# A change to a kernel

A Trainium2 kernel in Tile for eight cores. Each change is traced through the code before it is run; then its result is given, and at the end why.

## The inputs

From the reference program:

~~~python
kernel_name = 'mk_sandwich_d1_jaxref_r4_6669b2'
~~~

The reference program's inputs, by name, type and shape, before any split over the cores:

~~~text
L0_attn_x: bfloat16 [8, 512, 256]
L0_attn_w_q: bfloat16 [256, 1024]
L0_attn_w_kv: bfloat16 [256, 2048]
L0_attn_w_out: bfloat16 [1024, 256]
L0_attn_b_out: bfloat16 [256]
L0_attn_scale: bfloat16 [1, 16, 1, 1]
L0_ffn_w1_w: bfloat16 [1024, 256]
L0_ffn_w1_s: bfloat16 [1024]
L0_ffn_w2_w: bfloat16 [1024, 256]
L0_ffn_w2_s: bfloat16 [1024]
L0_ffn_h1_w: bfloat16 [1024, 1024]
L0_ffn_h1_s: bfloat16 [1024]
L0_ffn_h2_w: bfloat16 [1024, 1024]
L0_ffn_h2_s: bfloat16 [1024]
L0_ffn_w3_w: bfloat16 [256, 1024]
L0_ffn_w3_s: bfloat16 [256]
~~~

## The kernel

This version passes the check below.

~~~python
import concourse.bass as bass
from concourse import mybir
from concourse.masks import make_identity
AF = mybir.ActivationFunctionType
ALU = mybir.AluOpType
BF = mybir.dt.bfloat16
F32 = mybir.dt.float32
SHARD = ("core_a", "core_b", "hbm")
ALL = [list(range(8))]
PSUM = bass.MemoryType.PSUM
def input_shard_spec():
    return {
        "L0_attn_x": (SHARD, None, None),
        "L0_ffn_w1_w": (SHARD, None),
        "L0_ffn_w2_w": (SHARD, None),
        "L0_ffn_h1_w": (SHARD, None),
        "L0_ffn_h2_w": (SHARD, None),
        "L0_ffn_w3_w": (None, SHARD),
    }
def kernel(tc, ins, outs):
    nc = tc.nc
    I = {k.replace("L0_", ""): v[tuple(slice(None) for _ in v.shape)] for k, v in ins.items()}
    out = outs[0]
    from contextlib import ExitStack
    with ExitStack() as ctx:
        cst = ctx.enter_context(tc.tile_pool(name="cst", bufs=1))
        x_sb = cst.tile([128, 4, 256], BF, name="x_sb")
        nc.sync.dma_start(out=x_sb[:], in_=I["attn_x"][0].rearrange("(t p) d -> p t d", p=128))
        wq = cst.tile([128, 2, 1024], BF, name="wq")
        wk = cst.tile([128, 2, 1024], BF, name="wk")
        wv = cst.tile([128, 2, 1024], BF, name="wv")
        wq_d = I["attn_w_q"].rearrange("(k p) n -> p k n", p=128)
        wkv_d = I["attn_w_kv"].rearrange("(k p) n -> p k n", p=128)
        nc.sync.dma_start(out=wq[:, :, 0:512], in_=wq_d[:, :, 0:512])
        nc.sync.dma_start(out=wk[:, :, 0:512], in_=wkv_d[:, :, 0:512])
        raw12 = cst.tile([128, 512], BF, name="raw12")
        rawh1 = cst.tile([128, 1024], BF, name="rawh1")
        rawh2 = cst.tile([128, 1024], BF, name="rawh2")
        raw3 = cst.tile([128, 2, 128], BF, name="raw3")
        nc.scalar.dma_start(out=raw12[:, 0:256], in_=I["ffn_w1_w"])
        nc.scalar.dma_start(out=raw12[:, 256:512], in_=I["ffn_w2_w"])
        nc.scalar.dma_start(out=rawh1[:], in_=I["ffn_h1_w"])
        scl = cst.tile([128, 16], BF, name="scl")
        nc.gpsimd.dma_start(out=scl[:], in_=I["attn_scale"].rearrange("a h b c -> (a b c) h").to_broadcast([128, 16]))
        srow = cst.tile([34, 128], BF, name="srow")
        for n, nm in enumerate(("w1_s", "w2_s", "h1_s", "h2_s")):
            nc.gpsimd.dma_start(out=srow[n * 8:n * 8 + 8, :], in_=I["ffn_" + nm].rearrange("(a p) -> a p", p=128))
        nc.gpsimd.dma_start(out=srow[32:34, :], in_=I["ffn_w3_s"].rearrange("(a p) -> a p", p=128))
        nc.sync.dma_start(out=wv[:, :, 0:512], in_=wkv_d[:, :, 1024:1536])
        nc.sync.dma_start(out=wv[:, :, 512:1024], in_=wkv_d[:, :, 1536:2048])
        nc.sync.dma_start(out=rawh2[:], in_=I["ffn_h2_w"])
        nc.sync.dma_start(out=raw3[:], in_=I["ffn_w3_w"].rearrange("(a p) i -> p a i", p=128))
        nc.sync.dma_start(out=wq[:, :, 512:1024], in_=wq_d[:, :, 512:1024])
        nc.sync.dma_start(out=wk[:, :, 512:1024], in_=wkv_d[:, :, 512:1024])
        wo = cst.tile([128, 8, 256], BF, name="wo")
        nc.sync.dma_start(out=wo[:], in_=I["attn_w_out"].rearrange("(k p) n -> p k n", p=128))
        bo = cst.tile([128, 256], BF, name="bo")
        nc.gpsimd.memset(bo[:], 0.0)
        nc.sync.dma_start(out=bo[0:1, :], in_=I["attn_b_out"].rearrange("(a n) -> a n", a=1))
        ident = cst.tile([128, 128], BF, name="ident")
        make_identity(nc, ident[:])
        sel2 = cst.tile([128, 2], BF, name="sel2")
        nc.vector.memset(sel2[:], 0.0)
        nc.vector.memset(sel2[0:64, 0:1], 1.0)
        nc.vector.memset(sel2[64:128, 1:2], 1.0)
        ones1 = cst.tile([128, 128], BF, name="ones1")
        nc.vector.memset(ones1[:], 1.0)
        selT = cst.tile([128, 4, 128], BF, name="selT")
        for b in range(4):
            nc.vector.tensor_copy(out=selT[:, b, :].rearrange("p (h d) -> p h d", d=64), in_=ident[:, 2 * b:2 * b + 2].unsqueeze(2).to_broadcast([128, 2, 64]))
        rbs = [cst.tile([128, 4, 128], BF, name=f"rb{i}") for i in range(2)]
        for t in rbs:
            nc.gpsimd.memset(t[:], 0.0)
        nhalf = cst.tile([128, 4], F32, name="nhalf")
        nc.vector.memset(nhalf[:], -0.5)
        V = cst.tile([128, 4, 16, 65], BF, name="V")
        nc.vector.memset(V[:, :, :, 64:65], 1.0)
        nc.scalar.preload_act_table_set("natural_log_exp_and_others")
        G1 = cst.tile([128, 8, 512], BF, name="G1")
        G2 = cst.tile([128, 8, 1024], BF, name="G2")
        G3 = cst.tile([128, 8, 1280], BF, name="G3")
        qk = ctx.enter_context(tc.tile_pool(name="qk", bufs=1))
        wrk = ctx.enter_context(tc.tile_pool(name="wrk", bufs=2))
        sml = ctx.enter_context(tc.tile_pool(name="sml", bufs=4))
        def allgather(dst, src):
            with tc.collective(replica_groups=ALL, shared_outs=[dst[:]], sems=1) as cc:
                cc.remote_dma_broadcast_einops(dst[:], src[:], remote_sem=cc.sems[0], repeat="R p f -> S p R f")
                cc.wait_inc(cc.sems[0], 16, acquire=[dst[:]])
        OT = [qk.tile([128, 512], BF, name=f"OT{p}") for p in range(8)]
        with tc.tile_pool(name="ps", bufs=2, space=PSUM) as ps:
            mv = sml.tile([128, 4, 2], F32, name="mv")
            for t in range(4):
                st = sml.tile([128, 6], F32, name="st")
                nc.vector.bn_stats(out=st[:], in_=x_sb[:, t, :])
                nc.vector.bn_aggr(out=mv[:, t, :], in_=st[:])
            rs = sml.tile([128, 4], F32, name="rs")
            nc.vector.tensor_scalar(out=rs[:], in0=mv[:, :, 1], scalar1=1e-5, scalar2=None, op0=ALU.add)
            nc.scalar.activation(rs[:], rs[:], AF.Ln)
            nc.scalar.activation(rs[:], rs[:], AF.Exp, scale=-0.5)
            xn = wrk.tile([128, 4, 256], BF, name="xn", bufs=1)
            xnT = cst.tile([128, 2, 512], BF, name="xnT")
            for t in range(4):
                nc.vector.tensor_scalar(out=xn[:, t, :], in0=x_sb[:, t, :], scalar1=mv[:, t, 0:1], scalar2=rs[:, t:t + 1], op0=ALU.subtract, op1=ALU.mult)
            tp = ps.tile([128, 2, 512], BF, name="tpx", tag="pj")
            for t in range(4):
                for k in range(2):
                    nc.tensor.transpose(tp[:, k, t * 128:(t + 1) * 128], xn[:, t, k * 128:(k + 1) * 128], ident[:])
            nc.vector.tensor_copy(out=xnT[:], in_=tp[:])
            esc = cst.tile([128, 16], F32, name="esc")
            nc.scalar.activation(esc[:], scl[:], AF.Exp)
            nc.vector.tensor_scalar(out=esc[:], in0=esc[:], scalar1=1024.0, scalar2=None, op0=ALU.mult)
            qh, kh = [None] * 8, [None] * 8
            def group(g):
                raws = {}
                sqs = {}
                for a, w in ((0, wq), (1, wk)):
                    for pp in range(2):
                        p = 2 * g + pp
                        pt = ps.tile([128, 512], F32, name="pt", tag="pj")
                        for k in range(2):
                            nc.tensor.matmul(pt[:], lhsT=w[:, k, p * 128:(p + 1) * 128], rhs=xnT[:, k, :], start=(k == 0), stop=(k == 1))
                        raw = wrk.tile([128, 512], BF, name="raw", bufs=8)
                        nc.scalar.copy(raw[:], pt[:])
                        raws[a, pp] = raw
                        sq = wrk.tile([128, 512], BF, name="sq", bufs=4)
                        nc.gpsimd.tensor_tensor(out=sq[:], in0=raw[:], in1=raw[:], op=ALU.mult)
                        sqs[a, pp] = sq
                ss = ps.tile([128, 4, 8], F32, name="ss", tag="pj")
                for a in range(2):
                    for pp in range(2):
                        c = a * 4 + pp * 2
                        for t in range(4):
                            nc.tensor.matmul(ss[:, t, c:c + 2], lhsT=sqs[a, pp][:, t * 128:(t + 1) * 128], rhs=sel2[:], start=True, stop=True)
                sm = sml.tile([128, 4, 8], F32, name="sm")
                nc.vector.tensor_scalar(out=sm[:], in0=ss[:], scalar1=1e-24, scalar2=None, op0=ALU.max)
                nc.scalar.activation(sm[:], sm[:], AF.Ln, scale=float(2 ** 20))
                r = sml.tile([128, 4, 8], F32, name="r")
                nc.scalar.activation(r[:], sm[:], AF.Exp, scale=-0.5)
                rb = rbs[g % 2]
                e4 = esc[:, g * 4:(g + 1) * 4].unsqueeze(1).to_broadcast([128, 4, 4])
                nc.vector.tensor_tensor(out=rb[:, :, 0:4], in0=r[:, :, 0:4], in1=e4, op=ALU.mult)
                nc.vector.tensor_scalar(out=rb[:, :, 4:8], in0=r[:, :, 4:8], scalar1=1024.0, scalar2=None, op0=ALU.mult)
                tr = ps.tile([128, 512], BF, name="tr", tag="pj")
                for t in range(4):
                    nc.tensor.transpose(tr[:, t * 128:(t + 1) * 128], rb[:, t, :], ident[:])
                rT = sml.tile([128, 512], BF, name="rT", bufs=2)
                nc.vector.tensor_copy(out=rT[:], in_=tr[:])
                for pp in range(2):
                    for a, dst in ((0, qh), (1, kh)):
                        bc = ps.tile([128, 512], F32, name="bc", tag="pj")
                        nc.tensor.matmul(bc[:], lhsT=selT[:, a * 2 + pp, :], rhs=rT[:], start=True, stop=True)
                        d = qk.tile([128, 512], BF, name=f"h{a}_{2 * g + pp}")
                        nc.vector.tensor_tensor(out=d[:], in0=bc[:], in1=raws[a, pp][:], op=ALU.mult)
                        dst[2 * g + pp] = d
            def vproj(hh):
                for t in range(4):
                    pt = ps.tile([128, 512], F32, name="pt", tag="pj")
                    for k in range(2):
                        nc.tensor.matmul(pt[:], lhsT=xnT[:, k, t * 128:(t + 1) * 128], rhs=wv[:, k, hh * 512:(hh + 1) * 512], start=(k == 0), stop=(k == 1))
                    nc.vector.tensor_copy(out=V[:, t, hh * 8:(hh + 1) * 8, 0:64], in_=pt[:].rearrange("p (h d) -> p h d", d=64))
            def scores(p):
                PT = wrk.tile([128, 4, 2, 512], BF, name="PT")
                for j in range(4):
                    S = ps.tile([128, 2, 512], F32, name="S", tag="S")
                    for hh in range(2):
                        sl = slice(hh * 64, hh * 64 + 64)
                        nc.tensor.matmul(S[:, hh, :], lhsT=kh[p][sl, j * 128:(j + 1) * 128], rhs=qh[p][sl, :], start=True, stop=True)
                    nc.scalar.activation(PT[:, j, :, :], S[:], AF.Exp)
                return PT
            def av(p, PT):
                osb = wrk.tile([128, 4, 128], BF, name="osb")
                for hh in range(2):
                    O = ps.tile([128, 4, 65], F32, name="O", tag="O")
                    for t in range(4):
                        for j in range(4):
                            nc.tensor.matmul(O[:, t, :], lhsT=PT[:, j, hh, t * 128:(t + 1) * 128], rhs=V[:, j, 2 * p + hh, :], start=(j == 0), stop=(j == 3))
                    ri = sml.tile([128, 4, 1], F32, name="ri")
                    nc.vector.reciprocal(out=ri[:], in_=O[:, :, 64:65])
                    nc.vector.tensor_tensor(out=osb[:, :, hh * 64:hh * 64 + 64], in0=O[:, :, 0:64], in1=ri[:].to_broadcast([128, 4, 64]), op=ALU.mult)
                tp = ps.tile([128, 512], BF, name="tpo", tag="pj")
                for t in range(4):
                    nc.tensor.transpose(tp[:, t * 128:(t + 1) * 128], osb[:, t, :], ident[:])
                nc.vector.tensor_copy(out=OT[p][:], in_=tp[:])
            group(0)
            loc1 = cst.tile([128, 512], BF, name="loc1")
            loc2 = cst.tile([128, 1024], BF, name="loc2")
            loc3 = cst.tile([128, 1280], BF, name="loc3")
            scol = cst.tile([128, 34], F32, name="scol")
            def tblocks(dst, blocks):
                tw = ps.tile([128, 1024], BF, name="tw", tag="pj")
                n = len(blocks)
                for b, src in enumerate(blocks):
                    nc.tensor.transpose(tw[:, b * 128:(b + 1) * 128], src, ident[:])
                nc.vector.tensor_copy(out=dst, in_=tw[:, 0:n * 128])
            tblocks(loc1[:], [raw12[:, b * 128:(b + 1) * 128] for b in range(4)])
            allgather(G1, loc1)
            tblocks(loc2[:], [rawh1[:, b * 128:(b + 1) * 128] for b in range(8)])
            allgather(G2, loc2)
            ts = ps.tile([128, 34], BF, name="ts", tag="pj")
            nc.tensor.transpose(ts[:], srow[:], ident[0:34, 0:34])
            nc.vector.tensor_copy(out=scol[:], in_=ts[:])
            vproj(0)
            PT = scores(0)
            vproj(1)
            for a in range(2):
                nc.vector.tensor_scalar(out=raw3[:, a, :], in0=raw3[:, a, :], scalar1=scol[:, 32 + a:33 + a], scalar2=None, op0=ALU.mult)
            tblocks(loc3[:, 0:1024], [rawh2[:, b * 128:(b + 1) * 128] for b in range(8)])
            tblocks(loc3[:, 1024:1280], [raw3[:, a, :] for a in range(2)])
            allgather(G3, loc3)
            for p in range(8):
                if p < 7 and (p + 1) % 2 == 1:
                    nxt = scores(p + 1)
                    av(p, PT)
                    if p // 2 + 1 < 4:
                        group(p // 2 + 1)
                elif p < 7:
                    nxt = scores(p + 1)
                    av(p, PT)
                else:
                    av(p, PT)
                PT = nxt
        with tc.tile_pool(name="ps2", bufs=2, space=PSUM) as ps:
            x2 = cst.tile([128, 4, 256], F32, name="x2")
            xn2T = cst.tile([128, 2, 512], BF, name="xn2T")
            def ln_stats(src):
                st = sml.tile([128, 6], F32, name="st")
                m = sml.tile([128, 2], F32, name="m")
                nc.vector.bn_stats(out=st[:], in_=src)
                nc.vector.bn_aggr(out=m[:], in_=st[:])
                r = sml.tile([128, 1], F32, name="rst")
                nc.vector.tensor_scalar(out=r[:], in0=m[:, 1:2], scalar1=1e-5, scalar2=None, op0=ALU.add)
                nc.gpsimd.tensor_tensor(out=r[:], in0=r[:], in1=nhalf[:, 0:1], op=ALU.pow)
                return m, r
            def attn_out(t):
                y = ps.tile([128, 256], F32, name="y", tag="y")
                for p in range(8):
                    nc.tensor.matmul(y[:], lhsT=OT[p][:, t * 128:(t + 1) * 128], rhs=wo[:, p, :], start=(p == 0), stop=False)
                nc.tensor.matmul(y[:], lhsT=ones1[:], rhs=bo[:], start=False, stop=True)
                m, r = ln_stats(y[:])
                tmp = wrk.tile([128, 256], F32, name="tmp")
                nc.vector.tensor_scalar(out=tmp[:], in0=y[:], scalar1=m[:, 0:1], scalar2=r[:], op0=ALU.subtract, op1=ALU.mult)
                nc.vector.tensor_tensor(out=x2[:, t, :], in0=tmp[:], in1=x_sb[:, t, :], op=ALU.add)
                m, r = ln_stats(x2[:, t, :])
                xn = wrk.tile([128, 256], BF, name="xn2")
                nc.vector.tensor_scalar(out=xn[:], in0=x2[:, t, :], scalar1=m[:, 0:1], scalar2=r[:], op0=ALU.subtract, op1=ALU.mult)
                tp = ps.tile([128, 2, 128], BF, name="tp2", tag="y")
                for k in range(2):
                    nc.tensor.transpose(tp[:, k, :], xn[:, k * 128:(k + 1) * 128], ident[:])
                nc.scalar.copy(xn2T[:, :, t * 128:(t + 1) * 128], tp[:])
            h = [[[cst.tile([128, 256], BF, name=f"h{l}_{c}_{m}") for m in range(8)] for c in range(2)] for l in range(3)]
            def w12(c):
                cs = slice(c * 256, (c + 1) * 256)
                for m in range(8):
                    z1 = ps.tile([128, 256], F32, name="z1", tag="z")
                    z2 = ps.tile([128, 256], F32, name="z2", tag="z2")
                    for k in range(2):
                        nc.tensor.matmul(z1[:], lhsT=G1[:, m, k * 128:(k + 1) * 128], rhs=xn2T[:, k, cs], start=(k == 0), stop=(k == 1))
                    for k in range(2):
                        nc.tensor.matmul(z2[:], lhsT=G1[:, m, 256 + k * 128:256 + (k + 1) * 128], rhs=xn2T[:, k, cs], start=(k == 0), stop=(k == 1))
                    s = wrk.tile([128, 256], F32, name="s")
                    nc.scalar.activation(s[:], z1[:], AF.Silu, scale=scol[:, m:m + 1])
                    nc.vector.scalar_tensor_tensor(out=h[0][c][m][:], in0=z2[:], scalar=scol[:, 8 + m:9 + m], in1=s[:], op0=ALU.mult, op1=ALU.mult)
            def hid(l, c):
                G = G2 if l == 1 else G3
                for m in range(8):
                    z = ps.tile([128, 256], F32, name="z", tag="z")
                    for k in range(8):
                        nc.tensor.matmul(z[:], lhsT=G[:, m, k * 128:(k + 1) * 128], rhs=h[l - 1][c][k][:], start=(k == 0), stop=(k == 7))
                    col = 8 + l * 8 + m
                    nc.scalar.activation(h[l][c][m][:], z[:], AF.Gelu, scale=scol[:, col:col + 1])
            fin = cst.tile([128, 4, 256], BF, name="fin")
            EV = [cst.tile([128, 8, 512], BF, name=f"EV{c}") for c in range(2)]
            def last(c):
                for tt in range(2):
                    t = 2 * c + tt
                    y = ps.tile([128, 256], F32, name="y3", tag="y")
                    for k in range(8):
                        nc.tensor.matmul(y[:], lhsT=h[2][c][k][:, tt * 128:(tt + 1) * 128], rhs=G3[:, k, 1024:1280], start=(k == 0), stop=(k == 7))
                    m, r = ln_stats(y[:])
                    tmp = wrk.tile([128, 256], F32, name="tmp")
                    nc.vector.tensor_scalar(out=tmp[:], in0=y[:], scalar1=m[:, 0:1], scalar2=r[:], op0=ALU.subtract, op1=ALU.mult)
                    nc.vector.tensor_tensor(out=fin[:, t, :], in0=tmp[:], in1=x2[:, t, :], op=ALU.add)
                src = fin[:, 2 * c:2 * c + 2, :].rearrange("p t d -> p (t d)")
                with tc.collective(replica_groups=ALL, shared_outs=[EV[c][:]], sems=1) as cc:
                    cc.remote_dma_broadcast_einops(EV[c][:], src, remote_sem=cc.sems[0], repeat="R p f -> S p R f")
                    cc.wait_inc(cc.sems[0], 16, acquire=[EV[c][:]])
                for r in range(8):
                    eng = nc.sync if r % 2 == 0 else nc.scalar
                    eng.dma_start(out=out[r, c * 256:(c + 1) * 256, :].rearrange("(t p) d -> p t d", p=128), in_=EV[c][:, r, :].rearrange("p (t d) -> p t d", d=256))
            for t in range(4):
                attn_out(t)
            w12(0)
            w12(1)
            hid(1, 0)
            hid(1, 1)
            hid(2, 0)
            last(0)
            hid(2, 1)
            last(1)
~~~

## The check

Each version is built for the chip and then run in the instruction-level simulator with its race detector on. The run must end, and the outputs must be finite and agree with the reference within bounds. A version can fail by a data race, a semaphore race, a deadlock, NaN or inf, wrong values, a read of memory that it has not written, or a refusal by the build. The simulator fills memory that was never written with NaN and refuses most reads of bytes that still belong to an earlier tile. Tile gives a tile its slot at its first write; tiles of one tag take their slots in the order in which the code first writes them, while other ready work may be reordered; a deadlock over slots is found when the kernel is built.

## Change 1, to the kernel above

~~~diff
--- before.py
+++ after.py
@@ -65,235 +65,297 @@
         nc.vector.memset(sel2[64:128, 1:2], 1.0)
         ones1 = cst.tile([128, 128], BF, name="ones1")
         nc.vector.memset(ones1[:], 1.0)
+        warm = cst.tile([128, 512], BF, name="warm")
+        nc.vector.memset(warm[:], 0.0)
+        nhalf = cst.tile([128, 4], F32, name="nhalf")
+        nc.vector.memset(nhalf[:], -0.5)
         selT = cst.tile([128, 4, 128], BF, name="selT")
         for b in range(4):
             nc.vector.tensor_copy(out=selT[:, b, :].rearrange("p (h d) -> p h d", d=64), in_=ident[:, 2 * b:2 * b + 2].unsqueeze(2).to_broadcast([128, 2, 64]))
         rbs = [cst.tile([128, 4, 128], BF, name=f"rb{i}") for i in range(2)]
         for t in rbs:
             nc.gpsimd.memset(t[:], 0.0)
-        nhalf = cst.tile([128, 4], F32, name="nhalf")
-        nc.vector.memset(nhalf[:], -0.5)
         V = cst.tile([128, 4, 16, 65], BF, name="V")
-        nc.vector.memset(V[:, :, :, 64:65], 1.0)
+        nc.gpsimd.memset(V[:, :, :, 64:65], 1.0)
         nc.scalar.preload_act_table_set("natural_log_exp_and_others")
         G1 = cst.tile([128, 8, 512], BF, name="G1")
         G2 = cst.tile([128, 8, 1024], BF, name="G2")
         G3 = cst.tile([128, 8, 1280], BF, name="G3")
+        loc1 = cst.tile([128, 512], BF, name="loc1")
+        loc2 = cst.tile([128, 1024], BF, name="loc2")
+        loc3 = cst.tile([128, 1280], BF, name="loc3")
+        scol = cst.tile([128, 34], F32, name="scol")
+        hs1 = cst.tile([128, 8], F32, name="hs1")
+        s12 = cst.tile([128, 8], F32, name="s12")
         qk = ctx.enter_context(tc.tile_pool(name="qk", bufs=1))
         wrk = ctx.enter_context(tc.tile_pool(name="wrk", bufs=2))
         sml = ctx.enter_context(tc.tile_pool(name="sml", bufs=4))
+        ps = ctx.enter_context(tc.tile_pool(name="ps", bufs=2, space=PSUM))
+        def pj(shape, dt, name):
+            return ps.tile(shape, dt, name=name, tag="pj", bufs=3)
         def allgather(dst, src):
             with tc.collective(replica_groups=ALL, shared_outs=[dst[:]], sems=1) as cc:
-                cc.remote_dma_broadcast_einops(dst[:], src[:], remote_sem=cc.sems[0], repeat="R p f -> S p R f")
+                cc.remote_dma_broadcast_einops(dst[:], src, remote_sem=cc.sems[0], repeat="R p f -> S p R f")
                 cc.wait_inc(cc.sems[0], 16, acquire=[dst[:]])
-        OT = [qk.tile([128, 512], BF, name=f"OT{p}") for p in range(8)]
-        with tc.tile_pool(name="ps", bufs=2, space=PSUM) as ps:
-            mv = sml.tile([128, 4, 2], F32, name="mv")
-            for t in range(4):
+        OT = [[qk.tile([128, 256], BF, name=f"OT{c}_{p}") for p in range(8)] for c in range(2)]
+        for i in range(6):
+            wps = ps.tile([128, 512], F32, name="wps", tag="O", bufs=1)
+            for _ in range(2):
+                nc.tensor.matmul(wps[:], lhsT=ones1[:], rhs=warm[:], start=True, stop=True)
+        mv = cst.tile([128, 4, 2], F32, name="mv")
+        xn = cst.tile([128, 4, 256], BF, name="xn")
+        xnT = cst.tile([128, 2, 512], BF, name="xnT")
+        for c in range(2):
+            for t in (2 * c, 2 * c + 1):
                 st = sml.tile([128, 6], F32, name="st")
                 nc.vector.bn_stats(out=st[:], in_=x_sb[:, t, :])
                 nc.vector.bn_aggr(out=mv[:, t, :], in_=st[:])
-            rs = sml.tile([128, 4], F32, name="rs")
-            nc.vector.tensor_scalar(out=rs[:], in0=mv[:, :, 1], scalar1=1e-5, scalar2=None, op0=ALU.add)
-            nc.scalar.activation(rs[:], rs[:], AF.Ln)
-            nc.scalar.activation(rs[:], rs[:], AF.Exp, scale=-0.5)
-            xn = wrk.tile([128, 4, 256], BF, name="xn", bufs=1)
-            xnT = cst.tile([128, 2, 512], BF, name="xnT")
+            for t in (2 * c, 2 * c + 1):
+                nc.vector.tensor_scalar(out=xn[:, t, :], in0=x_sb[:, t, :], scalar1=mv[:, t, 0:1], scalar2=None, op0=ALU.subtract)
+            tp = pj([128, 2, 256], BF, "tpx")
+            for t in range(2):
+                for k in range(2):
+                    nc.tensor.transpose(tp[:, k, t * 128:(t + 1) * 128], xn[:, 2 * c + t, k * 128:(k + 1) * 128], ident[:])
+            nc.scalar.copy(xnT[:, :, c * 256:(c + 1) * 256], tp[:])
+        var = cst.tile([128, 4, 1], F32, name="var")
+        nc.vector.tensor_scalar(out=var[:], in0=mv[:, :, 1:2], scalar1=1e-5, scalar2=None, op0=ALU.add)
+        irs2 = cst.tile([128, 4, 1], F32, name="irs2")
+        nc.vector.reciprocal(out=irs2[:], in_=var[:])
+        rs = cst.tile([128, 4, 1], F32, name="rs")
+        nc.scalar.activation(rs[:], var[:], AF.Ln)
+        nc.scalar.activation(rs[:], rs[:], AF.Exp, scale=-0.5)
+        esc = cst.tile([128, 16], F32, name="esc")
+        nc.scalar.activation(esc[:], scl[:], AF.Exp)
+        rsk = cst.tile([128, 4, 1], F32, name="rsk")
+        nc.vector.tensor_scalar(out=rsk[:], in0=rs[:], scalar1=1024.0, scalar2=None, op0=ALU.mult)
+        rse = cst.tile([128, 4, 16], F32, name="rse")
+        nc.vector.tensor_tensor(out=rse[:], in0=rsk[:].to_broadcast([128, 4, 16]), in1=esc[:].unsqueeze(1).to_broadcast([128, 4, 16]), op=ALU.mult)
+        raws, sqs, rTs = {}, {}, {}
+        qh, kh = [None] * 8, [None] * 8
+        def A(g):
+            for pp in range(2):
+                for a, w in ((0, wq), (1, wk)):
+                    p = 2 * g + pp
+                    pt = pj([128, 512], F32, "pt")
+                    for k in range(2):
+                        nc.tensor.matmul(pt[:], lhsT=w[:, k, p * 128:(p + 1) * 128], rhs=xnT[:, k, :], start=(k == 0), stop=(k == 1))
+                    raw = wrk.tile([128, 512], BF, name="raw", bufs=8)
+                    nc.scalar.copy(raw[:], pt[:])
+                    raws[a, p] = raw
+                    sq = wrk.tile([128, 512], BF, name="sq", bufs=6)
+                    nc.vector.tensor_tensor(out=sq[:], in0=raw[:], in1=raw[:], op=ALU.mult)
+                    sqs[a, p] = sq
+        def B(g):
+            ss = pj([128, 4, 8], F32, "ss")
+            for pp in range(2):
+                for a in range(2):
+                    c = a * 4 + pp * 2
+                    for t in range(4):
+                        nc.tensor.matmul(ss[:, t, c:c + 2], lhsT=sqs[a, 2 * g + pp][:, t * 128:(t + 1) * 128], rhs=sel2[:], start=True, stop=True)
+            sm = sml.tile([128, 4, 8], F32, name="sm")
+            nc.vector.tensor_tensor(out=sm[:], in0=ss[:], in1=irs2[:].to_broadcast([128, 4, 8]), op=ALU.mult)
+            nc.vector.tensor_scalar(out=sm[:], in0=sm[:], scalar1=1e-24, scalar2=None, op0=ALU.max)
+            nc.scalar.activation(sm[:], sm[:], AF.Ln, scale=float(2 ** 20))
+            r = sml.tile([128, 4, 8], F32, name="r")
+            nc.scalar.activation(r[:], sm[:], AF.Exp, scale=-0.5)
+            rb = rbs[g % 2]
+            nc.vector.tensor_tensor(out=rb[:, :, 0:4], in0=r[:, :, 0:4], in1=rse[:, :, g * 4:(g + 1) * 4], op=ALU.mult)
+            nc.vector.tensor_tensor(out=rb[:, :, 4:8], in0=r[:, :, 4:8], in1=rsk[:].to_broadcast([128, 4, 4]), op=ALU.mult)
+            tr = pj([128, 512], BF, "tr")
             for t in range(4):
-                nc.vector.tensor_scalar(out=xn[:, t, :], in0=x_sb[:, t, :], scalar1=mv[:, t, 0:1], scalar2=rs[:, t:t + 1], op0=ALU.subtract, op1=ALU.mult)
-            tp = ps.tile([128, 2, 512], BF, name="tpx", tag="pj")
+                nc.tensor.transpose(tr[:, t * 128:(t + 1) * 128], rb[:, t, :], ident[:])
+            rT = wrk.tile([128, 512], BF, name="rT", bufs=2)
+            nc.vector.tensor_copy(out=rT[:], in_=tr[:])
+            rTs[g] = rT
+        def C(g):
+            for pp in range(2):
+                for a, dst in ((0, qh), (1, kh)):
+                    p = 2 * g + pp
+                    bc = pj([128, 512], F32, "bc")
+                    nc.tensor.matmul(bc[:], lhsT=selT[:, a * 2 + pp, :], rhs=rTs[g][:], start=True, stop=True)
+                    d = qk.tile([128, 512], BF, name=f"h{a}_{p}")
+                    nc.vector.tensor_tensor(out=d[:], in0=bc[:], in1=raws[a, p][:], op=ALU.mult)
+                    dst[p] = d
+        def vproj(hh):
             for t in range(4):
-                for k in range(2):
-                    nc.tensor.transpose(tp[:, k, t * 128:(t + 1) * 128], xn[:, t, k * 128:(k + 1) * 128], ident[:])
-            nc.vector.tensor_copy(out=xnT[:], in_=tp[:])
-            esc = cst.tile([128, 16], F32, name="esc")
-            nc.scalar.activation(esc[:], scl[:], AF.Exp)
-            nc.vector.tensor_scalar(out=esc[:], in0=esc[:], scalar1=1024.0, scalar2=None, op0=ALU.mult)
-            qh, kh = [None] * 8, [None] * 8
-            def group(g):
-                raws = {}
-                sqs = {}
-                for a, w in ((0, wq), (1, wk)):
-                    for pp in range(2):
-                        p = 2 * g + pp
-                        pt = ps.tile([128, 512], F32, name="pt", tag="pj")
-                        for k in range(2):
-                            nc.tensor.matmul(pt[:], lhsT=w[:, k, p * 128:(p + 1) * 128], rhs=xnT[:, k, :], start=(k == 0), stop=(k == 1))
-                        raw = wrk.tile([128, 512], BF, name="raw", bufs=8)
-                        nc.scalar.copy(raw[:], pt[:])
-                        raws[a, pp] = raw
-                        sq = wrk.tile([128, 512], BF, name="sq", bufs=4)
-                        nc.gpsimd.tensor_tensor(out=sq[:], in0=raw[:], in1=raw[:], op=ALU.mult)
-                        sqs[a, pp] = sq
-                ss = ps.tile([128, 4, 8], F32, name="ss", tag="pj")
-                for a in range(2):
-                    for pp in range(2):
-                        c = a * 4 + pp * 2
-                        for t in range(4):
-                            nc.tensor.matmul(ss[:, t, c:c + 2], lhsT=sqs[a, pp][:, t * 128:(t + 1) * 128], rhs=sel2[:], start=True, stop=True)
-                sm = sml.tile([128, 4, 8], F32, name="sm")
-                nc.vector.tensor_scalar(out=sm[:], in0=ss[:], scalar1=1e-24, scalar2=None, op0=ALU.max)
-                nc.scalar.activation(sm[:], sm[:], AF.Ln, scale=float(2 ** 20))
-                r = sml.tile([128, 4, 8], F32, name="r")
-                nc.scalar.activation(r[:], sm[:], AF.Exp, scale=-0.5)
-                rb = rbs[g % 2]
-                e4 = esc[:, g * 4:(g + 1) * 4].unsqueeze(1).to_broadcast([128, 4, 4])
-                nc.vector.tensor_tensor(out=rb[:, :, 0:4], in0=r[:, :, 0:4], in1=e4, op=ALU.mult)
-                nc.vector.tensor_scalar(out=rb[:, :, 4:8], in0=r[:, :, 4:8], scalar1=1024.0, scalar2=None, op0=ALU.mult)
-                tr = ps.tile([128, 512], BF, name="tr", tag="pj")
-                for t in range(4):
-                    nc.tensor.transpose(tr[:, t * 128:(t + 1) * 128], rb[:, t, :], ident[:])
-                rT = sml.tile([128, 512], BF, name="rT", bufs=2)
-                nc.vector.tensor_copy(out=rT[:], in_=tr[:])
-                for pp in range(2):
-                    for a, dst in ((0, qh), (1, kh)):
-                        bc = ps.tile([128, 512], F32, name="bc", tag="pj")
-                        nc.tensor.matmul(bc[:], lhsT=selT[:, a * 2 + pp, :], rhs=rT[:], start=True, stop=True)
-                        d = qk.tile([128, 512], BF, name=f"h{a}_{2 * g + pp}")
-                        nc.vector.tensor_tensor(out=d[:], in0=bc[:], in1=raws[a, pp][:], op=ALU.mult)
-                        dst[2 * g + pp] = d
-            def vproj(hh):
-                for t in range(4):
-                    pt = ps.tile([128, 512], F32, name="pt", tag="pj")
-                    for k in range(2):
-                        nc.tensor.matmul(pt[:], lhsT=xnT[:, k, t * 128:(t + 1) * 128], rhs=wv[:, k, hh * 512:(hh + 1) * 512], start=(k == 0), stop=(k == 1))
-                    nc.vector.tensor_copy(out=V[:, t, hh * 8:(hh + 1) * 8, 0:64], in_=pt[:].rearrange("p (h d) -> p h d", d=64))
-            def scores(p):
-                PT = wrk.tile([128, 4, 2, 512], BF, name="PT")
-                for j in range(4):
-                    S = ps.tile([128, 2, 512], F32, name="S", tag="S")
+                pt = pj([128, 512], F32, "pt")
+                for k in range(2):
+                    nc.tensor.matmul(pt[:], lhsT=xnT[:, k, t * 128:(t + 1) * 128], rhs=wv[:, k, hh * 512:(hh + 1) * 512], start=(k == 0), stop=(k == 1))
+                dst = V[:, t, hh * 8:(hh + 1) * 8, 0:64]
+                src = pt[:].rearrange("p (h d) -> p h d", d=64)
+                if t % 2 == 0:
+                    nc.vector.tensor_scalar(out=dst, in0=src, scalar1=rs[:, t, :], scalar2=None, op0=ALU.mult)
+                else:
+                    nc.scalar.mul(dst, src, rs[:, t, :])
+        PTs = {}
+        def S(c, p):
+            PT = wrk.tile([128, 2, 2, 2, 256], BF, name="PT", bufs=3)
+            for jj in range(2):
+                s = ps.tile([128, 2, 2, 256], F32, name="S", tag="S", bufs=2)
+                for j in range(2):
                     for hh in range(2):
                         sl = slice(hh * 64, hh * 64 + 64)
-                        nc.tensor.matmul(S[:, hh, :], lhsT=kh[p][sl, j * 128:(j + 1) * 128], rhs=qh[p][sl, :], start=True, stop=True)
-                    nc.scalar.activation(PT[:, j, :, :], S[:], AF.Exp)
-                return PT
-            def av(p, PT):
-                osb = wrk.tile([128, 4, 128], BF, name="osb")
-                for hh in range(2):
-                    O = ps.tile([128, 4, 65], F32, name="O", tag="O")
-                    for t in range(4):
-                        for j in range(4):
-                            nc.tensor.matmul(O[:, t, :], lhsT=PT[:, j, hh, t * 128:(t + 1) * 128], rhs=V[:, j, 2 * p + hh, :], start=(j == 0), stop=(j == 3))
-                    ri = sml.tile([128, 4, 1], F32, name="ri")
-                    nc.vector.reciprocal(out=ri[:], in_=O[:, :, 64:65])
-                    nc.vector.tensor_tensor(out=osb[:, :, hh * 64:hh * 64 + 64], in0=O[:, :, 0:64], in1=ri[:].to_broadcast([128, 4, 64]), op=ALU.mult)
-                tp = ps.tile([128, 512], BF, name="tpo", tag="pj")
-                for t in range(4):
-                    nc.tensor.transpose(tp[:, t * 128:(t + 1) * 128], osb[:, t, :], ident[:])
-                nc.vector.tensor_copy(out=OT[p][:], in_=tp[:])
-            group(0)
-            loc1 = cst.tile([128, 512], BF, name="loc1")
-            loc2 = cst.tile([128, 1024], BF, name="loc2")
-            loc3 = cst.tile([128, 1280], BF, name="loc3")
-            scol = cst.tile([128, 34], F32, name="scol")
-            def tblocks(dst, blocks):
-                tw = ps.tile([128, 1024], BF, name="tw", tag="pj")
-                n = len(blocks)
-                for b, src in enumerate(blocks):
-                    nc.tensor.transpose(tw[:, b * 128:(b + 1) * 128], src, ident[:])
-                nc.vector.tensor_copy(out=dst, in_=tw[:, 0:n * 128])
-            tblocks(loc1[:], [raw12[:, b * 128:(b + 1) * 128] for b in range(4)])
-            allgather(G1, loc1)
-            tblocks(loc2[:], [rawh1[:, b * 128:(b + 1) * 128] for b in range(8)])
-            allgather(G2, loc2)
-            ts = ps.tile([128, 34], BF, name="ts", tag="pj")
-            nc.tensor.transpose(ts[:], srow[:], ident[0:34, 0:34])
-            nc.vector.tensor_copy(out=scol[:], in_=ts[:])
-            vproj(0)
-            PT = scores(0)
-            vproj(1)
-            for a in range(2):
-                nc.vector.tensor_scalar(out=raw3[:, a, :], in0=raw3[:, a, :], scalar1=scol[:, 32 + a:33 + a], scalar2=None, op0=ALU.mult)
-            tblocks(loc3[:, 0:1024], [rawh2[:, b * 128:(b + 1) * 128] for b in range(8)])
-            tblocks(loc3[:, 1024:1280], [raw3[:, a, :] for a in range(2)])
-            allgather(G3, loc3)
-            for p in range(8):
-                if p < 7 and (p + 1) % 2 == 1:
-                    nxt = scores(p + 1)
-                    av(p, PT)
-                    if p // 2 + 1 < 4:
-                        group(p // 2 + 1)
-                elif p < 7:
-                    nxt = scores(p + 1)
-                    av(p, PT)
-                else:
-                    av(p, PT)
-                PT = nxt
-        with tc.tile_pool(name="ps2", bufs=2, space=PSUM) as ps:
-            x2 = cst.tile([128, 4, 256], F32, name="x2")
-            xn2T = cst.tile([128, 2, 512], BF, name="xn2T")
-            def ln_stats(src):
+                        jt = jj * 2 + j
+                        nc.tensor.matmul(s[:, hh, j, :], lhsT=kh[p][sl, jt * 128:(jt + 1) * 128], rhs=qh[p][sl, c * 256:(c + 1) * 256], start=True, stop=True)
+                nc.scalar.activation(PT[:, jj], s[:], AF.Exp)
+            PTs[c, p] = PT
+        def AV(c, p):
+            PT = PTs.pop((c, p))
+            osb = wrk.tile([128, 2, 128], BF, name="osb")
+            O = ps.tile([128, 2, 2, 65], F32, name="O", tag="O", bufs=1)
+            for hh in range(2):
+                for t in range(2):
+                    for j in range(4):
+                        nc.tensor.matmul(O[:, hh, t, :], lhsT=PT[:, j // 2, hh, j % 2, t * 128:(t + 1) * 128], rhs=V[:, j, 2 * p + hh, :], start=(j == 0), stop=(j == 3))
+            ri = sml.tile([128, 2, 2, 1], F32, name="ri")
+            nc.vector.reciprocal(out=ri[:], in_=O[:, :, :, 64:65])
+            nc.vector.tensor_tensor(out=osb[:].rearrange("p t (h d) -> p h t d", d=64), in0=O[:, :, :, 0:64], in1=ri[:].to_broadcast([128, 2, 2, 64]), op=ALU.mult)
+            tp = pj([128, 256], BF, "tpo")
+            for t in range(2):
+                nc.tensor.transpose(tp[:, t * 128:(t + 1) * 128], osb[:, t, :], ident[:])
+            nc.vector.tensor_copy(out=OT[c][p][:], in_=tp[:])
+        def tblocks(dst, blocks):
+            tw = pj([128, 1024], BF, "tw")
+            n = len(blocks)
+            for b, src in enumerate(blocks):
+                nc.tensor.transpose(tw[:, b * 128:(b + 1) * 128], src, ident[:])
+            nc.vector.tensor_copy(out=dst, in_=tw[:, 0:n * 128])
+        x2 = cst.tile([128, 4, 256], F32, name="x2")
+        xb = cst.tile([128, 4, 256], F32, name="xb")
+        xn2T = cst.tile([128, 2, 512], BF, name="xn2T")
+        def stats2(srcs, n=2):
+            m = sml.tile([128, n, 2], F32, name=f"m{n}")
+            for i in range(n):
                 st = sml.tile([128, 6], F32, name="st")
-                m = sml.tile([128, 2], F32, name="m")
-                nc.vector.bn_stats(out=st[:], in_=src)
-                nc.vector.bn_aggr(out=m[:], in_=st[:])
-                r = sml.tile([128, 1], F32, name="rst")
-                nc.vector.tensor_scalar(out=r[:], in0=m[:, 1:2], scalar1=1e-5, scalar2=None, op0=ALU.add)
-                nc.gpsimd.tensor_tensor(out=r[:], in0=r[:], in1=nhalf[:, 0:1], op=ALU.pow)
-                return m, r
-            def attn_out(t):
-                y = ps.tile([128, 256], F32, name="y", tag="y")
+                nc.vector.bn_stats(out=st[:], in_=srcs[i])
+                nc.vector.bn_aggr(out=m[:, i, :], in_=st[:])
+            r = sml.tile([128, n, 1], F32, name=f"rst{n}")
+            nc.vector.tensor_scalar(out=r[:], in0=m[:, :, 1:2], scalar1=1e-5, scalar2=None, op0=ALU.add)
+            nc.gpsimd.tensor_tensor(out=r[:], in0=r[:], in1=nhalf[:, 0:n].unsqueeze(2), op=ALU.pow)
+            return m, r
+        def OP(c):
+            y = pj([128, 2, 256], F32, "y")
+            for t in range(2):
                 for p in range(8):
-                    nc.tensor.matmul(y[:], lhsT=OT[p][:, t * 128:(t + 1) * 128], rhs=wo[:, p, :], start=(p == 0), stop=False)
-                nc.tensor.matmul(y[:], lhsT=ones1[:], rhs=bo[:], start=False, stop=True)
-                m, r = ln_stats(y[:])
+                    nc.tensor.matmul(y[:, t, :], lhsT=OT[c][p][:, t * 128:(t + 1) * 128], rhs=wo[:, p, :], start=(p == 0), stop=False)
+                nc.tensor.matmul(y[:, t, :], lhsT=ones1[:], rhs=bo[:], start=False, stop=True)
+            m, r = stats2([y[:, 0, :], y[:, 1, :]])
+            for t in range(2):
+                T = 2 * c + t
+                nc.vector.scalar_tensor_tensor(out=x2[:, T, :], in0=y[:, t, :], scalar=r[:, t, :], in1=x_sb[:, T, :], op0=ALU.mult, op1=ALU.add)
+            m2, r2 = stats2([x2[:, 2 * c, :], x2[:, 2 * c + 1, :]])
+            nb = sml.tile([128, 2, 1], F32, name="nb")
+            nc.vector.scalar_tensor_tensor(out=nb[:], in0=m2[:, :, 0:1], scalar=-1.0, in1=r2[:], op0=ALU.mult, op1=ALU.mult)
+            xn2 = wrk.tile([128, 2, 256], BF, name="xn2")
+            nc.scalar.activation(xn2[:, 0, :], x2[:, 2 * c, :], AF.Identity, scale=r2[:, 0, :], bias=nb[:, 0, :])
+            nc.vector.tensor_scalar(out=xn2[:, 1, :], in0=x2[:, 2 * c + 1, :], scalar1=r2[:, 1, :], scalar2=nb[:, 1, :], op0=ALU.mult, op1=ALU.add)
+            tp = pj([128, 2, 256], BF, "tp2")
+            for t in range(2):
+                for k in range(2):
+                    nc.tensor.transpose(tp[:, k, t * 128:(t + 1) * 128], xn2[:, t, k * 128:(k + 1) * 128], ident[:])
+            nc.scalar.copy(xn2T[:, :, c * 256:(c + 1) * 256], tp[:])
+            mr = sml.tile([128, 2, 1], F32, name="mr")
+            nc.vector.tensor_tensor(out=mr[:], in0=m[:, :, 0:1], in1=r[:], op=ALU.mult)
+            for t in range(2):
+                T = 2 * c + t
+                nc.gpsimd.tensor_tensor(out=xb[:, T, :], in0=x2[:, T, :], in1=mr[:, t, :].to_broadcast([128, 256]), op=ALU.subtract)
+        h = [[[cst.tile([128, 256], BF, name=f"h{l}_{c}_{m}") for m in range(8)] for c in range(2)] for l in range(2)]
+        h.append(h[0])
+        def w12(c):
+            cs = slice(c * 256, (c + 1) * 256)
+            for m in range(8):
+                z = ps.tile([128, 2, 512], F32, name="zz", tag="S", bufs=2)
+                z1, z2 = z[:, 0, 0:256], z[:, 1, 0:256]
+                for k in range(2):
+                    nc.tensor.matmul(z1, lhsT=G1[:, m, k * 128:(k + 1) * 128], rhs=xn2T[:, k, cs], start=(k == 0), stop=(k == 1))
+                for k in range(2):
+                    nc.tensor.matmul(z2, lhsT=G1[:, m, 256 + k * 128:256 + (k + 1) * 128], rhs=xn2T[:, k, cs], start=(k == 0), stop=(k == 1))
+                th = wrk.tile([128, 256], F32, name="th", bufs=3)
+                nc.scalar.activation(th[:], z1, AF.Tanh, scale=hs1[:, m:m + 1])
+                u = wrk.tile([128, 256], F32, name="u", bufs=3)
+                nc.vector.scalar_tensor_tensor(out=u[:], in0=th[:], scalar=1.0, in1=z1, op0=ALU.add, op1=ALU.mult)
+                nc.vector.scalar_tensor_tensor(out=h[0][c][m][:], in0=z2, scalar=s12[:, m:m + 1], in1=u[:], op0=ALU.mult, op1=ALU.mult)
+        def hid(l, c):
+            G = G2 if l == 1 else G3
+            for m in range(8):
+                z = pj([128, 256], F32, "z")
+                for k in range(8):
+                    nc.tensor.matmul(z[:], lhsT=G[:, m, k * 128:(k + 1) * 128], rhs=h[l - 1][c][k][:], start=(k == 0), stop=(k == 7))
+                col = 8 + l * 8 + m
+                nc.scalar.activation(h[l][c][m][:], z[:], AF.Gelu, scale=scol[:, col:col + 1])
+        fin = cst.tile([128, 4, 256], BF, name="fin")
+        def w3(c):
+            for tt in range(2):
+                t = 2 * c + tt
+                y = ps.tile([128, 256], F32, name="y3", tag="S", bufs=2)
+                for k in range(8):
+                    nc.tensor.matmul(y[:], lhsT=h[2][c][k][:, tt * 128:(tt + 1) * 128], rhs=G3[:, k, 1024:1280], start=(k == 0), stop=(k == 7))
+                m, r = stats2([y[:]], 1)
                 tmp = wrk.tile([128, 256], F32, name="tmp")
-                nc.vector.tensor_scalar(out=tmp[:], in0=y[:], scalar1=m[:, 0:1], scalar2=r[:], op0=ALU.subtract, op1=ALU.mult)
-                nc.vector.tensor_tensor(out=x2[:, t, :], in0=tmp[:], in1=x_sb[:, t, :], op=ALU.add)
-                m, r = ln_stats(x2[:, t, :])
-                xn = wrk.tile([128, 256], BF, name="xn2")
-                nc.vector.tensor_scalar(out=xn[:], in0=x2[:, t, :], scalar1=m[:, 0:1], scalar2=r[:], op0=ALU.subtract, op1=ALU.mult)
-                tp = ps.tile([128, 2, 128], BF, name="tp2", tag="y")
-                for k in range(2):
-                    nc.tensor.transpose(tp[:, k, :], xn[:, k * 128:(k + 1) * 128], ident[:])
-                nc.scalar.copy(xn2T[:, :, t * 128:(t + 1) * 128], tp[:])
-            h = [[[cst.tile([128, 256], BF, name=f"h{l}_{c}_{m}") for m in range(8)] for c in range(2)] for l in range(3)]
-            def w12(c):
-                cs = slice(c * 256, (c + 1) * 256)
-                for m in range(8):
-                    z1 = ps.tile([128, 256], F32, name="z1", tag="z")
-                    z2 = ps.tile([128, 256], F32, name="z2", tag="z2")
-                    for k in range(2):
-                        nc.tensor.matmul(z1[:], lhsT=G1[:, m, k * 128:(k + 1) * 128], rhs=xn2T[:, k, cs], start=(k == 0), stop=(k == 1))
-                    for k in range(2):
-                        nc.tensor.matmul(z2[:], lhsT=G1[:, m, 256 + k * 128:256 + (k + 1) * 128], rhs=xn2T[:, k, cs], start=(k == 0), stop=(k == 1))
-                    s = wrk.tile([128, 256], F32, name="s")
-                    nc.scalar.activation(s[:], z1[:], AF.Silu, scale=scol[:, m:m + 1])
-                    nc.vector.scalar_tensor_tensor(out=h[0][c][m][:], in0=z2[:], scalar=scol[:, 8 + m:9 + m], in1=s[:], op0=ALU.mult, op1=ALU.mult)
-            def hid(l, c):
-                G = G2 if l == 1 else G3
-                for m in range(8):
-                    z = ps.tile([128, 256], F32, name="z", tag="z")
-                    for k in range(8):
-                        nc.tensor.matmul(z[:], lhsT=G[:, m, k * 128:(k + 1) * 128], rhs=h[l - 1][c][k][:], start=(k == 0), stop=(k == 7))
-                    col = 8 + l * 8 + m
-                    nc.scalar.activation(h[l][c][m][:], z[:], AF.Gelu, scale=scol[:, col:col + 1])
-            fin = cst.tile([128, 4, 256], BF, name="fin")
-            EV = [cst.tile([128, 8, 512], BF, name=f"EV{c}") for c in range(2)]
-            def last(c):
-                for tt in range(2):
-                    t = 2 * c + tt
-                    y = ps.tile([128, 256], F32, name="y3", tag="y")
-                    for k in range(8):
-                        nc.tensor.matmul(y[:], lhsT=h[2][c][k][:, tt * 128:(tt + 1) * 128], rhs=G3[:, k, 1024:1280], start=(k == 0), stop=(k == 7))
-                    m, r = ln_stats(y[:])
-                    tmp = wrk.tile([128, 256], F32, name="tmp")
-                    nc.vector.tensor_scalar(out=tmp[:], in0=y[:], scalar1=m[:, 0:1], scalar2=r[:], op0=ALU.subtract, op1=ALU.mult)
-                    nc.vector.tensor_tensor(out=fin[:, t, :], in0=tmp[:], in1=x2[:, t, :], op=ALU.add)
-                src = fin[:, 2 * c:2 * c + 2, :].rearrange("p t d -> p (t d)")
-                with tc.collective(replica_groups=ALL, shared_outs=[EV[c][:]], sems=1) as cc:
-                    cc.remote_dma_broadcast_einops(EV[c][:], src, remote_sem=cc.sems[0], repeat="R p f -> S p R f")
-                    cc.wait_inc(cc.sems[0], 16, acquire=[EV[c][:]])
-                for r in range(8):
-                    eng = nc.sync if r % 2 == 0 else nc.scalar
-                    eng.dma_start(out=out[r, c * 256:(c + 1) * 256, :].rearrange("(t p) d -> p t d", p=128), in_=EV[c][:, r, :].rearrange("p (t d) -> p t d", d=256))
-            for t in range(4):
-                attn_out(t)
-            w12(0)
-            w12(1)
-            hid(1, 0)
-            hid(1, 1)
-            hid(2, 0)
-            last(0)
-            hid(2, 1)
-            last(1)
+                nc.vector.tensor_scalar(out=tmp[:], in0=y[:], scalar1=m[:, 0, 0:1], scalar2=None, op0=ALU.subtract)
+                nc.vector.scalar_tensor_tensor(out=fin[:, t, :], in0=tmp[:], scalar=r[:, 0, :], in1=xb[:, t, :], op0=ALU.mult, op1=ALU.add)
+                ev = cst.tile([128, 8, 256], BF, name=f"ev{t}")
+                allgather(ev, fin[:, t, :])
+                nc.sync.dma_start(out=out[:, t * 128:(t + 1) * 128, :].rearrange("r p d -> p r d"), in_=ev[:])
+        A(0)
+        vproj(0)
+        B(0)
+        tblocks(loc1[:], [raw12[:, b * 128:(b + 1) * 128] for b in range(4)])
+        allgather(G1, loc1[:])
+        A(1)
+        C(0)
+        S(0, 0)
+        tblocks(loc2[:], [rawh1[:, b * 128:(b + 1) * 128] for b in range(8)])
+        allgather(G2, loc2[:])
+        B(1)
+        S(0, 1)
+        AV(0, 0)
+        C(1)
+        A(2)
+        S(0, 2)
+        AV(0, 1)
+        ts = pj([128, 34], BF, "ts")
+        nc.tensor.transpose(ts[:], srow[:], ident[0:34, 0:34])
+        nc.vector.tensor_copy(out=scol[:], in_=ts[:])
+        nc.vector.tensor_scalar(out=hs1[:], in0=scol[:, 0:8], scalar1=0.5, scalar2=None, op0=ALU.mult)
+        nc.vector.tensor_tensor(out=s12[:], in0=hs1[:], in1=scol[:, 8:16], op=ALU.mult)
+        for a in range(2):
+            nc.vector.tensor_scalar(out=raw3[:, a, :], in0=raw3[:, a, :], scalar1=scol[:, 32 + a:33 + a], scalar2=None, op0=ALU.mult)
+        B(2)
+        vproj(1)
+        S(0, 3)
+        AV(0, 2)
+        C(2)
+        A(3)
+        S(0, 4)
+        AV(0, 3)
+        B(3)
+        tblocks(loc3[:, 0:1024], [rawh2[:, b * 128:(b + 1) * 128] for b in range(8)])
+        tblocks(loc3[:, 1024:1280], [raw3[:, a, :] for a in range(2)])
+        allgather(G3, loc3[:])
+        S(0, 5)
+        AV(0, 4)
+        C(3)
+        S(0, 6)
+        AV(0, 5)
+        S(0, 7)
+        AV(0, 6)
+        S(1, 0)
+        AV(0, 7)
+        S(1, 1)
+        AV(1, 0)
+        OP(0)
+        for p in range(2, 8):
+            S(1, p)
+            AV(1, p - 1)
+        nc.scalar.preload_act_table_set("gelu_and_others")
+        AV(1, 7)
+        w12(0)
+        OP(1)
+        hid(1, 0)
+        w12(1)
+        hid(2, 0)
+        hid(1, 1)
+        w3(0)
+        hid(2, 1)
+        w3(1)
~~~

### Trace

1. Hunks in order.
- Constants: `warm` is new, `nhalf` moves up, the `V[:, :, :, 64:65]` memset moves to `nc.gpsimd`, and `loc1..3`, `scol`, `hs1`, `s12` are allocated early.
- One PSUM pool `ps`: `pj` has 3 slots, `S` 2, `O` 1. `allgather` takes an AP as source.
- `OT` is split by query half. Six `wps` warm-up tiles use tag `O`.
- LN1 only subtracts the mean; `irs2`, `rs`, `rsk`, `rse` carry the variance.
- `group` becomes `A`, `B`, `C`. `vproj` scales by `rs`. `S`/`AV` work per half.
- `OP` replaces `attn_out`, with `xb` as residual. `w12` uses Tanh. `h[2]` aliases `h[0]`.
- `w3` gathers per 128-row tile into `ev{t}` and stores with one DMA. The schedule is rewritten, with a second table preload.

2. PSUM space. The largest `pj` tile is 2 KiB (`pt`, `tw` = 1024 × 2, `y` = 2 × 256 × 4): 3 banks. The `S` tile is 2·2·256·4 = 4 KiB and `zz` is 2·512·4 = 4 KiB: 2 banks × 2 slots = 4. `O` is at most 2 KiB (`wps`): 1. The total is 8 banks of 8, an exact fit.

3. SBUF in bytes per partition. `cst`: inputs and weights, up to `bo` and `ident`, 25120; `sel2` to `rbs` 4372; V 8320; G1–G3 45056; loc 5632; scales about 200; LN1 tiles about 4512; x2, xb, xn2T 10240; h 2·2·8·512 = 16384; fin 2048; ev 4·4096 = 16384. That is about 138300. `qk`: 16·512 + 16·1024 = 24576. `wrk`: raw 8192, sq 6144, rT 2048, PT 3·4096, osb 1024, xn2 2048, th 3072, u 3072, tmp 2048 = 39936. `sml` is about 2 KiB. The sum is near 204900, against about 208 KiB. About 8 KB is left, so padding of small tiles does not matter.

4. Do two row tiles share a bank in `S`? `s[:, hh, j, :]` has hh stride 2·256·4 = 2048 B, one bank. Partitions 0–63 (hh=0) always write bank 0 of the tile and 64–127 always bank 1. The layout `[128, 2, 2, 256]` with `hh` first closes it. A slot's next user waits for `nc.scalar.activation(PT[:, jj], s[:], AF.Exp)`.

5. Do start flags wipe open sums? The Trainium skill's PSUM page says a first matmul clears the bits of the whole bank, not its data. In `AV`, (hh,t)=(0,0) runs j=0..3 to its end before (0,1) starts; the last group is (1,1). In `OP`, `y[:, 0, :]` finishes its 9 matmuls before `y[:, 1, :]` begins. In `w12`, z1 and z2 lie in different banks. `ss` and `S` entries are single matmuls. No open group is cleared.

6. Is the norm algebra kept? Raw q equals true q / rs. `sm = ss * irs2` gives ss/(var+1e-5), the true sum of squares; `Ln` with 2^20 and `Exp` at -0.5 give 1/(1024·norm). The q factor is r·1024·rs·exp(scale), the k factor r·1024·rs. Partition and t index the token in `ss`, `rse` and `rsk` alike. V rows are tokens, scaled by `rs[:, t, :]`. Identical mathematically; the clamp now comes after the scaling, as before in effect.

7. `OP` drops the mean: x2 = y·r + x. The missing m·r is one constant per row, so the second LN's variance is unchanged and its mean absorbs the shift. `nb` = -m2·r2 and both halves of xn2 compute x2·r2 + nb. `xb` = x2 − m·r restores the true residual, and `w3` adds `xb[:, t, :]`. Values agree.

8. Silu: s1·z1·sigmoid = 0.5·s1·z1·(1+tanh(0.5·s1·z1)). `hs1` = 0.5·s1 and `s12` = hs1·s2. `u` = (th+1)·z1, then h = z2·s12·u. That matches. `scol` is written from `ts` before both products and long before `w12(0)`.

9. Operand legality. `u` reads th (SBUF) and z1 (PSUM); h reads z2 (PSUM) and u; x2 reads y and `x_sb`; `sm` reads ss and irs2. There is one PSUM input each, within the PSUM page's rule. Pool ops (`pow`, `xb`) touch SBUF only. In `AV` the output view `p h t d` has three free dims; `tensor_tensor` takes 3-D patterns, so it fits. `nc.scalar.mul` with a `[128,1]` operand is an activation scale, which the ScalarE page permits as a pointer.

10. Slots as a possible deadlock. raw, 8 slots: A(0)+A(1) fill 8, C(0) frees 4, and C(1) precedes A(2); C(2) precedes A(3). sq, 6 slots: B(0) precedes A(1), B(1) precedes A(2), B(2) precedes A(3). rT, 2 slots: C(0) precedes B(1), C(1) precedes B(2). PT, 3 slots: S(0,0), S(0,1), AV(0,0); later S(1,p), AV(1,p-1): 2 live at most. `O`, 1 slot: each is drained by `ri` and `osb` before the next, and the `wps` tiles have no reader to wait for. In `OP`, y and tp2 each need one of the three `pj` slots. Every request is met by earlier code, so no cycle forms.

11. Reads before writes. S(0,2) follows C(1), S(0,4) follows C(2), S(0,6) follows C(3). AV(0,0..3) needs heads 0–7 from vproj(0); AV(0,4) follows vproj(1). OP(0) follows AV(0,7); OP(1) follows AV(1,7); w12(0) reads only the xn2T half written by OP(0). The `V` ones column is written before any AV by tracked Pool work.

12. Does `h.append(h[0])` overwrite live data? hid(1,0) reads h[0][0] before hid(2,0) writes it; hid(1,1) precedes hid(2,1); w12(1) writes h[0][1] only. w3(0) reads h[0][0] after hid(2,0). Tile's tracking adds the write-after-read waits on the same tiles.

13. Same-bank access by ACT and DVE: `u` depends on `th`, so their reads of z1 are ordered; z2 is read by DVE alone. `bn_stats` of `y[:, 0, :]` against matmuls into `y[:, 1, :]` is one tensor and one bank, which Tile serialises.

14. Collectives: four `ev{t}` tiles are distinct and written once, so no remote write meets a reused buffer. `fin[:, t, :]` is `[128, 256]`, matching "p f" and dst `[128,8,256]`. Each has its own `cc.sems[0]`. The store views `out` as `p r d` = [128,8,256], row r from core r as before.

15. `preload_act_table_set("gelu_and_others")` sits after S(1,7), the last Exp. The ScalarE page says a missing function gives wrong values, but that a load is normally put before each activation that needs one. Tanh and Identity under that set rest on this; the printed lines show no fault.

16. Weighing: no fault found. The riskiest new access is hid(2,c) writing over h[0][c]; the call order hid(1,c) before hid(2,c) closes it. Remaining doubt lies in the activation-table preload and the exact PSUM fit. The forecast is a pass.

Verdict before the run: it passes the check (chance of passing: 82 in 100).

### Result

The version passed the check.

## Why change 1 passed

A near version was refused by the build:

~~~text
ValueError: Not enough space for pool "wrk" with 41 kb per partition, max_allocated=0 in MemoryType.SB. There was 40.6875 kb per partition left
Pool allocated at kernel.py:103
~~~

From that version to this one:

~~~diff
--- before.py
+++ after.py
@@ -143,5 +143,5 @@
                     nc.scalar.copy(raw[:], pt[:])
                     raws[a, p] = raw
-                    sq = wrk.tile([128, 512], BF, name="sq", bufs=8)
+                    sq = wrk.tile([128, 512], BF, name="sq", bufs=6)
                     nc.vector.tensor_tensor(out=sq[:], in0=raw[:], in1=raw[:], op=ALU.mult)
                     sqs[a, p] = sq
@@ -260,5 +260,6 @@
                 T = 2 * c + t
                 nc.gpsimd.tensor_tensor(out=xb[:, T, :], in0=x2[:, T, :], in1=mr[:, t, :].to_broadcast([128, 256]), op=ALU.subtract)
-        h = [[[cst.tile([128, 256], BF, name=f"h{l}_{c}_{m}") for m in range(8)] for c in range(2)] for l in range(3)]
+        h = [[[cst.tile([128, 256], BF, name=f"h{l}_{c}_{m}") for m in range(8)] for c in range(2)] for l in range(2)]
+        h.append(h[0])
         def w12(c):
             cs = slice(c * 256, (c + 1) * 256)
~~~

The place where the near version failed is SBUF space, and the cut slots and the aliasing pay for it. The near version had `sq` at `bufs=8` and `h` built for `range(3)`. Its `wrk` recounts to 41984 bytes, exactly the message's 41 kb, against 40.6875 kb left. The rule, that a pool must fit in what earlier pools leave, comes from the message.

Here `sq` with `bufs=6` brings `wrk` to 39936 bytes (39 KiB), and `range(2)` with `h.append(h[0])` drops 16 tiles of 512 bytes, 8 KiB. By that count 48.6875 KiB is left, so `wrk` and the small `sml` fit. Either saving alone would get `wrk` past this message; whether `sml` would then fit with `bufs=6` alone was not run.

Both savings fit the code order. `B(0)` stands before `A(1)`, `B(1)` before `A(2)` and `B(2)` before `A(3)`, so in code order at most four `sq` tiles are unread at any point. For the alias, `hid(1, c)` reads every `h[0][c]` before `hid(2, c)` rewrites them, and `w3(c)` reads them only afterwards. Tile orders these accesses by its tracked dependencies.

On a chip. No chip run of this version is shown, and a pass in the simulator leaves that open.

The trace in hindsight. Step 3 decided it, with step 10 on the `sq` slots and step 12 on the alias. Step 3's 39936 bytes for `wrk` recounts. Its `cst` total of about 138300 agrees with the message: with `qk` and the 8 KiB of the third `h` layer it leaves about 40.9 KiB of 208 KiB, near the printed 40.6875. Step 15 rested on the builder's placing of table loads, and step 14 on the collective's semaphores; how either works is not in the printed lines. The pass settles the doubt of step 16 on the PSUM fit of 8 banks.

To carry over. When slots are cut or one tile list is reused for a later layer to fit SBUF, add up the pools in bytes, then check in code order that each old tile's last read precedes the write that takes its place.
